# A change to a kernel

A Trainium2 kernel in raw Bass. Each change is traced through the code before it is run; then its result is given, and at the end why.

## The inputs

From the reference program:

~~~python
kernel_name = 'mk_audio_tower_d4_tok_audfeat512_r4_ff4e6c'
~~~

The reference program's inputs, by name, type and shape:

~~~text
x: float32 [16, 375, 128]
L0_tok_W: float32 [128, 640]
L0_tok_b: float32 [128]
L0_attn_w_qkv: float32 [1536, 128]
L0_attn_u_qkv: float32 [128]
L0_attn_sigma_qkv: float32 []
L0_attn_w_out: float32 [128, 512]
L0_attn_b_out: float32 [128]
L0_attn_u_out: float32 [512]
L0_attn_sigma_out: float32 []
L0_attn_temperature: float32 []
L0_ffn_weight: float32 [128, 128]
L1_attn_Wq: float32 [128, 128]
L1_attn_bq: float32 [128]
L1_attn_Wk: float32 [128, 128]
L1_attn_bk: float32 [128]
L1_attn_Wv: float32 [128, 128]
L1_attn_bv: float32 [128]
L1_attn_Wo: float32 [128, 128]
L1_attn_bo: float32 [128]
L1_attn_gamma: float32 [128]
L1_attn_beta: float32 [128]
L1_ffn_Wg: float32 [128, 8]
L1_ffn_W: float32 [8, 128, 512]
L1_ffn_V: float32 [8, 128, 512]
L1_ffn_W2: float32 [8, 512, 128]
L2_attn_w_q_u: float32 [128, 512]
L2_attn_w_k_u: float32 [128, 512]
L2_attn_w_v_u: float32 [128, 512]
L2_attn_w_q_c: float32 [128, 512]
L2_attn_w_k_c: float32 [128, 512]
L2_attn_w_v_c: float32 [128, 512]
L2_attn_w_out: float32 [512, 128]
L2_ffn_gamma: float32 [128]
L2_ffn_beta: float32 [128]
L2_ffn_Wd: float32 [64, 128, 128]
L2_ffn_spline_bases: float32 [64, 128, 16]
L2_ffn_spline_slopes: float32 [64, 128, 16]
L2_ffn_Wu: float32 [64, 128, 128]
L2_ffn_scale: float32 [64]
L3_attn_Wq: float32 [128, 128]
L3_attn_Wk: float32 [128, 128]
L3_attn_Wv: float32 [128, 128]
L3_attn_gn_weight: float32 [128]
L3_attn_gn_bias: float32 [128]
L3_ffn_router_w: float32 [128, 8]
L3_ffn_router_b: float32 [8]
L3_ffn_gate_up_proj: float32 [8, 128, 512]
L3_ffn_gate_up_proj_bias: float32 [8, 512]
L3_ffn_down_proj: float32 [8, 256, 128]
L3_ffn_down_proj_bias: float32 [8, 128]
~~~

## The kernel

This version passes the check below. Parts that the changes do not touch are left out, as marked.

~~~python
from contextlib import ExitStack
import numpy as np
import concourse.bass as bass
from concourse import mybir
F32 = mybir.dt.float32
BF16 = mybir.dt.bfloat16
I32 = mybir.dt.int32
U32 = mybir.dt.uint32
U8 = mybir.dt.uint8
ALU = mybir.AluOpType
ACT = mybir.ActivationFunctionType
AX = mybir.AxisListType
P = 128
NB = 16
TIN = 375
# ... lines 16 to 23 left out
EPS = 1e-5
# ... lines 25 to 28 left out
    def sb(name, shape, dt=F32):
        return ctx.enter_context(nc.sbuf_tensor(f"{prefix}_{name}", shape, dt))
# ... lines 31 to 49 left out
def tdnn_stage(nc, chip, dram):
    with ExitStack() as ctx:
        sb, sem = open_stage(nc, ctx, "tdnn")
        xT = sb("xT", [P, NB * TIN])
        wT = sb("wT", [P, TAPS, P])
        bias = sb("bias", [P, 1])
# ... lines 56 to 61 left out
        ROWS = NB // 4
        @block.sync
        def _(sp):
            sp.dma_start(wT[:, :, :], dram["tok_wT"]).then_inc(w_in, 16)
            sp.dma_start(bias[:, :], dram["tok_b"]).then_inc(w_in, 16)
            for q in range(4):
                part = slice(q * ROWS * TIN, (q + 1) * ROWS * TIN)
                sp.dma_start(xT[:, part], dram["xT"][:, part]).then_inc(x_in[q], 16)
# ... lines 70 to 89 left out
        def _(act):
            act.wait_ge(w_in, 32)
            act.preload_act_table(ACT.Exp)
            act.sem_inc(bank_free, 2)
            with act.Fori(0, NB // 2) as i:
                for j in range(2):
                    act.wait_ge(conv_done, 2 * i + j + 1)
                    nc.scalar.activation(chip.hT[:, 2 * i + j, 0:T], chip.bank[j][:, 0:T], ACT.Relu,
                                         bias=bias[:, 0:1]).then_inc(bank_free, 1)
# ... lines 99 to 103 left out
def norm_stage(nc, chip, name, src, dst, gamma=None, beta=None, add_to=None, centre=None, average=None, on_sync=None, between=None):
    with ExitStack() as ctx:
        sb, sem = open_stage(nc, ctx, name)
        W = 2 * CH
        N = NTOK // W
# ... lines 109 to 148 left out
        def _(act):
# ... lines 150 to 158 left out
            for n in range(N):
# ... lines 160 to 164 left out
                nc.scalar.activation(rstd[:, n % 2, :].rearrange("p (k c) -> p k c", k=2), var, ACT.Ln,
                                     bias=chip.eps[:, 0:1]).then_inc(logged, 1)
                act.wait_ge(logged, n + 1)
                nc.scalar.activation(rstd[:, n % 2, :], rstd[:, n % 2, :], ACT.Exp, scale=-0.5).then_inc(rooted, 1)
            act.preload_act_table(ACT.Exp)
        @block.vector
        def _(dve):
            for n in range(N):
# ... lines 173 to 176 left out
                part = dst[:, cols].rearrange("p (k c) -> p k c", k=2)
                root = rstd[:, n % 2, :].rearrange("p (k c) -> p k c", k=2)
                if add_to is None:
                    nc.vector.tensor_tensor(part, cen[n % 3], root, ALU.mult).then_inc(scaled, 1)
                else:
                    nc.vector.scalar_tensor_tensor(out=part, in0=cen[n % 3], scalar=gamma, in1=root, op0=ALU.mult,
# ... lines 183 to 187 left out
DH = 64
# ... lines 189 to 192 left out
def spectral_stage(nc, chip, dram):
    with ExitStack() as ctx:
        sb, sem = open_stage(nc, ctx, "sn")
# ... lines 196 to 207 left out
        part = sb("part", [P, 2])
# ... lines 209 to 242 left out
        def _(dve):
# ... lines 244 to 270 left out
            nc.vector.tensor_tensor(part[:, :], ratio[:, :], inv[:, :], ALU.mult).then_inc(dve_step, 1)
            dve.wait_ge(dve_step, 13)
            nc.vector.tensor_tensor(inv[:, :], part[:, :], root[:, :], ALU.add).then_inc(dve_step, 1)
# ... lines 274 to 277 left out
            nc.vector.tensor_tensor(part[:, 0:1], root[:, 0:1], temp[:, :], ALU.mult).then_inc(dve_step, 1)
            dve.wait_ge(dve_step, 16)
            nc.vector.tensor_scalar(chip.a0_wT[:, 0:INNER], chip.a0_wT[:, 0:INNER], part[:, 0:1], None,
# ... lines 281 to 291 left out
def attention0_stage(nc, chip, dram):
    with ExitStack() as ctx:
        sb, sem = open_stage(nc, ctx, "at0")
        RING = 6
# ... lines 296 to 320 left out
        S, TB = chip.pairs[0:2], chip.pairs[2]
# ... lines 322 to 326 left out
        def there(i, kind, off):
            return kind == "mid" or 0 <= i + off < NB
        def offset(name):
            return 1 if name in NEXT else -1 if name == "y" else 0
        def in_row(i):
            return [m for m in NAMES if there(i, "edge", offset(m))]
# ... lines 333 to 357 left out
        def _(pool):
# ... lines 359 to 361 left out
            def row(i, kind, par):
                for d in range(HALVES):
                    for k in range(2):
                        s = (2 * d + k - 2) % PSTEPS
                        back = 0 if d >= 1 else -1
                        if there(i, kind, back):
                            n = PSTEPS * (i + back) + s
                            pool.wait_ge(inv_done, n + 1)
                            for e in range(2):
                                prow = probs[:, s % RING, e, 0:T]
                                ins = nc.gpsimd.tensor_scalar(prow, prow, inverse[:, s % RING, e:e + 1], 1.0, ALU.mult,
                                                              ALU.mult)
                            ins.then_inc(probs_done, 1)
# ... lines 375 to 379 left out
        def _(pe):
            pe.wait_ge(pads, 1)
            def misc(i, kind, par, name):
                if not there(i, kind, offset(name)):
# ... lines 384 to 403 left out
            def scores(i, kind, s):
# ... lines 405 to 409 left out
                for e in range(2):
                    at = slice(DH * e, DH * e + DH)
                    mm = nc.tensor.matmul(S[s % 2][:, e, 0:T], qT[at, hp, t * P:(t + 1) * P], kT[at, hp, 0:T])
# ... lines 413 to 415 left out
            def turn(i, kind, d, k):
                s, back = late(d, k)
                if not there(i, kind, back):
# ... lines 419 to 423 left out
                for e in range(2):
                    for j in range(QT):
                        mm = nc.tensor.transpose(TB[:, e, j * P:(j + 1) * P], probs[:, s % RING, e, j * P:(j + 1) * P],
                                                 chip.ident[:, :])
                mm.then_inc(turned, 1)
            def weigh(i, kind, hp, back):
                if not there(i, kind, back):
# ... lines 431 to 445 left out
            def row(i, kind, par):
                for d in range(HALVES):
                    if there(i, kind, 0):
# ... lines 449 to 460 left out
        def _(act):
            def keep(i, kind, name):
                if name == "y" or not there(i, kind, offset(name)):
# ... lines 464 to 472 left out
            def exponent(i, s):
                for e in range(2):
# ... lines 475 to 477 left out
                    nc.scalar.activation(prow, prow, ACT.Exp, scale=-1.0, bias=negmax[:, s % RING, e:e + 1],
                                         accum_out=rowsum[:, s % RING, e:e + 1]).then_inc(exp_done, 1)
            def row(i, kind, par):
                for d in range(HALVES):
                    if there(i, kind, 0):
                        exponent(i, 2 * d)
                    keep(i, kind, MISC[d][0])
                    if there(i, kind, 0):
                        exponent(i, 2 * d + 1)
                    if d in PV_AT and there(i, kind, 0 if d >= 4 else -1):
# ... lines 488 to 495 left out
        def _(dve):
            def mask(i, s):
# ... lines 498 to 501 left out
                dve.sem_inc(scores_seen, 1)
# ... lines 503 to 506 left out
            def invert(i, kind, d, k):
                s = (2 * d + k - 2) % PSTEPS
                back = 0 if d >= 1 else -1
                if not there(i, kind, back):
# ... lines 511 to 514 left out
            def keep_turned(i, kind, d, k):
                s, back = late(d, k)
                if not there(i, kind, back):
# ... lines 518 to 523 left out
                nc.vector.tensor_copy(probsT[:, hp % 2, :, :, t * P:(t + 1) * P],
                                      TB[:, :, 0:TP].rearrange("p e (j q) -> p e j q", j=QT)).then_inc(turned_out, 1)
            def row(i, kind, par):
                for d in range(HALVES):
                    if there(i, kind, 0):
# ... lines 529 to 531 left out
                    if there(i, kind, 0):
                        mask(i, 2 * d + 1)
                    invert(i, kind, d, 1)
                    if d == 3 and there(i, kind, -1):
# ... lines 536 to 542 left out
def fp8_stage(nc, chip, dram, xn):
    with ExitStack() as ctx:
        sb, sem = open_stage(nc, ctx, "fp8")
# ... lines 546 to 552 left out
        scale = sb("scale", [P, 2])
# ... lines 554 to 584 left out
        def _(dve):
# ... lines 586 to 597 left out
            nc.vector.tensor_scalar(scale[:, :], inv[:, :], FP8_MAX, None, ALU.mult).then_inc(step, 1)
            dve.wait_ge(step, 3)
            nc.vector.reciprocal(unscale[:, :], scale[:, :]).then_inc(step, 1)
# ... lines 601 to 615 left out
            quantise(wq[:, :], chip.f0_w[:, :], scale[:, 1:2], t[:, 0, 0:P], m[:, 0, 0:P], w_ready, 0).then_inc(w_ready, 1)
# ... lines 617 to 624 left out
            for g in range(PIECES):
                cols = slice(g * W, (g + 1) * W)
                quantise(q[:, cols], xn[:, cols], scale[:, 0:1], t[:, g % 2, :], m[:, g % 2, :], step,
# ... lines 628 to 639 left out
def attention1_stage(nc, chip, dram, xn):
    with ExitStack() as ctx:
        sb, sem = open_stage(nc, ctx, "at1")
# ... lines 643 to 683 left out
        def there(i, kind, off):
            return kind == "mid" or 0 <= i + off < NB
        def in_row(i, kind):
            return [m for m in MISC if there(i, kind, OFFSET[m])]
# ... lines 688 to 709 left out
        def _(pool):
# ... lines 711 to 719 left out
            def row(i, kind, par):
# ... lines 721 to 723 left out
                if there(i, kind, 1):
# ... lines 725 to 737 left out
        def _(sp):
            def row(i, kind, par):
                if there(i, kind, -2):
# ... lines 741 to 748 left out
                if there(i, kind, 1):
# ... lines 750 to 765 left out
                if there(i, kind, -1):
# ... lines 767 to 778 left out
        def _(pe):
            pe.wait_ge(pads, 6)
            def turn(source, at):
                return nc.tensor.transpose(M[:, at * P:(at + 1) * P], source, chip.ident[:, :])
            def field(par, t, b, which):
                return qk[:, par, t, b, which, :, :].rearrange("p g c -> p (g c)")
            def misc(i, kind, par, name):
                if not there(i, kind, OFFSET[name]):
# ... lines 787 to 815 left out
            def direct(i, kind, par, s):
# ... lines 817 to 824 left out
                for e, g in enumerate(groups):
                    at = slice(32 * g, 32 * g + 32)
                    mm = nc.tensor.matmul(PAIR[2 * s % 3][:, e, 0:T], qT[at, par, b, t * P:(t + 1) * P],
                                          kT[at, par, b, 0:T])
                mm.then_inc(direct_done, 1)
            def turned(i, kind, par, s):
# ... lines 831 to 842 left out
                for e, g in enumerate(groups):
                    at = slice(32 * g, 32 * g + 32)
                    mm = nc.tensor.matmul(PAIR[(2 * s + 1) % 3][0:n, e, 0:T],
                                          kT[at, par if back == 0 else 1 - par, b, t * P:t * P + n], qmax[at, b, 0:T])
# ... lines 847 to 858 left out
            def row(i, kind, par):
                for s in range(STEPS):
                    if there(i, kind, 0):
# ... lines 862 to 864 left out
                    if s == 4 and there(i, kind, -1):
                        weigh(i, kind, par, 0)
                    if s == 10 and there(i, kind, -1):
                        weigh(i, kind, par, 1)
                    if there(i, kind, lagged(s)[2]):
# ... lines 870 to 874 left out
        def _(act):
            act.wait_ge(pads, 6)
            def keep(i, kind, par, name):
                if name not in ("q0", "q1", "k0", "k1", "max0", "max1", "ctx") or not there(i, kind, OFFSET[name]):
# ... lines 879 to 905 left out
            def row(i, kind, par):
                for s in range(STEPS):
                    for name in at_step(s)[:1]:
                        keep(i, kind, par, name)
                    if s == 4 and there(i, kind, -1):
                        keep_out(i, kind, 0)
                    if s == 10 and there(i, kind, -1):
                        keep_out(i, kind, 1)
                    if there(i, kind, lagged(s)[2]):
# ... lines 915 to 919 left out
        def _(dve):
            dve.wait_ge(pads, 6)
            def keep(i, kind, par, name):
                if name[:3] not in ("pro", "out", "y") or not there(i, kind, OFFSET[name]):
# ... lines 924 to 953 left out
            def row(i, kind, par):
                for s in range(STEPS):
                    if there(i, kind, 0):
# ... lines 957 to 962 left out
        sb, sem = open_stage(nc, ctx, name)
# ... lines 964 to 971 left out
QGELU = 1.702
PARTS = 3
# ... lines 974 to 979 left out
def dispatch_stage(nc, chip, name, xn, w_router, b_router, moe):
    with ExitStack() as ctx:
        sb, sem = open_stage(nc, ctx, name)
# ... lines 983 to 1001 left out
        before = sb("before", [P, PARTS])
# ... lines 1003 to 1066 left out
        def _(dve):
            at = [0]
            def then(ins):
                at[0] += 1
                ins.then_inc(step, 1)
                dve.wait_ge(step, at[0])
# ... lines 1073 to 1087 left out
            assert at[0] == ONE_DONE
# ... lines 1089 to 1092 left out
            assert at[0] == SCAN_DONE
# ... lines 1094 to 1116 left out
            assert at[0] == DIAG_DONE
            then(nc.vector.tensor_tensor(moe.weight[1][:, :], moe.weight[1][:, :], moe.weight[0][:, :], ALU.mult))
            first = at[0]
# ... lines 1120 to 1131 left out
def routed_stage(nc, chip, name, moe, F, biased):
    with ExitStack() as ctx:
        sb, sem = open_stage(nc, ctx, name)
        R = 4
# ... lines 1136 to 1165 left out
        y_done = sem("y_done")
        y_kept = sem("y_kept")
# ... lines 1168 to 1174 left out
        TB, TH, Y, CB = chip.bank[4], chip.bank[5], chip.bank[6], chip.bank[7]
# ... lines 1176 to 1207 left out
        def _(sp):
# ... lines 1209 to 1217 left out
            for n in range(MOE_BLOCKS + OUT_LAG):
                if n + R - 1 < MOE_BLOCKS:
                    load(n + R - 1)
                if n >= OUT_LAG:
                    m = n - OUT_LAG
                    sp.wait_ge(y_kept, m + 1)
                    sp.dma_start(chip.part_y[part_of(m)][rows_of(m), :], y[:, m % R, :]).then_inc(stored[m % R], 16)
        @block.tensor
        def _(pe):
            def turn(n):
# ... lines 1228 to 1230 left out
                nc.tensor.transpose(TB[:, 0:P], xs[:, n % R, :], chip.ident[:, :]).then_inc(turned, 1)
            def finish(n, expert):
                pe.wait_ge(hT_ready, n + 1)
                if n >= 1:
                    pe.wait_ge(y_kept, n)
                for f in range(F):
                    down = (chip.f3_wd if biased else chip.f1_w2)[:, bass.ds(expert, 1), f, :]
                    mm = nc.tensor.matmul(Y[:, 0:P], hT[:, n % 2, f * P:(f + 1) * P], down, start=(f == 0),
                                          stop=(f == F - 1))
                mm.then_inc(y_done, 1)
# ... lines 1241 to 1281 left out
        def _(act):
            act.preload_act_table(ACT.Silu)
            def keep_x(n):
# ... lines 1285 to 1287 left out
                nc.scalar.activation(xT[:, n % 2, :], TB[:, 0:P], ACT.Copy).then_inc(xT_ready, 1)
            def keep_hidden(n):
                act.wait_ge(hid_turned, n + 1)
                if n >= 2:
                    act.wait_ge(y_done, n - 1)
                nc.scalar.activation(hT[:, n % 2, :], TH[:, 0:W], ACT.Copy).then_inc(hT_ready, 1)
            def bend(n):
                if n >= 2:
                    act.wait_ge(hid_done, n - 1)
                if biased:
                    act.wait_ge(lin_done, n + 1)
                    nc.scalar.activation(silu[:, n % 2, :], lin[:, n % 2, 0:W], ACT.Silu,
                                         scale=QGELU).then_inc(silu_done, 1)
# ... lines 1301 to 1315 left out
        def _(dve):
            def keep_y(n, expert):
                dve.wait_ge(y_done, n + 1)
                if n >= R:
                    dve.wait_ge(stored[n % R], 16 * (n // R))
                if biased:
                    nc.vector.tensor_tensor(y[:, n % R, :], Y[:, 0:P], chip.f3_bdown[:, bass.ds(expert, 1), :].rearrange("p a c -> p (a c)"),
                                            ALU.add).then_inc(y_kept, 1)
                else:
                    nc.vector.tensor_copy(y[:, n % R, :], Y[:, 0:P]).then_inc(y_kept, 1)
# ... lines 1326 to 1405 left out
    chip.a2_w = {n: later("a2_" + n, [P, INNER]) for n in ("qu", "ku", "vu", "qc", "kc", "vc")}
    chip.a2_wo = later("a2_wo", [P, PAIRS, P])
    chip.look_mask = later("look_mask", [P, 2, P])
    chip.past_mask = later("past_mask", [P, 2, P])
    chip.future = later("future", [P, 2, P])
def attention2_stage(nc, chip, dram):
    with ExitStack() as ctx:
        sb, sem = open_stage(nc, ctx, "at2")
        NPAIR = NB * PAIRS
        STEPS = NPAIR * QT
        RING = 6
# ... lines 1417 to 1476 left out
        def part(p, t, N):
# ... lines 1478 to 1486 left out
        def _(pe):
# ... lines 1488 to 1514 left out
            for s in range(FIRST, LAST):
# ... lines 1516 to 1566 left out
                if turn_of(s):
# ... lines 1568 to 1573 left out
                    for e in range(2):
                        for j in range(u + 1):
                            mm = nc.tensor.transpose(ST[:, e, base + j * P:base + (j + 1) * P],
                                                     part(q, u, TP)[:, e, j * P:(j + 1) * P], chip.ident[:, :])
# ... lines 1578 to 1582 left out
        def _(act):
# ... lines 1584 to 1588 left out
            for s in range(FIRST, LAST):
                p, t = divmod(s, QT)
                if 0 <= s < STEPS:
# ... lines 1592 to 1594 left out
                    nc.scalar.activation(both[:, p % 2, t, :, near(t):CH], RAW[:, :, near(t):CH], ACT.Tanh,
                                         scale=0.5 * SCALE2).then_inc(look_bent, 1)
# ... lines 1597 to 1600 left out
                if 0 <= r < STEPS:
                    q, u = divmod(r, QT)
                    for e in range(2):
                        act.wait_ge(max_done, 2 * r + e + 1)
                        prow = part(q, u, (u + 1) * P)[:, e, :]
                        nc.scalar.activation(prow, prow, ACT.Exp, scale=-1.0, bias=negmax[:, r % RING, e:e + 1],
                                             accum_out=rowsum[:, r % RING, e:e + 1]).then_inc(exp_done, 1)
                r = s - 1
                if 0 <= r < STEPS:
# ... lines 1610 to 1613 left out
                    nc.scalar.activation(bent[:, r % 2, :, 0:(u + 1) * P], SU[:, :, 0:(u + 1) * P], ACT.Tanh,
                                         scale=-1.0).then_inc(tanh_done, 1)
# ... lines 1616 to 1619 left out
        def _(dve):
# ... lines 1621 to 1634 left out
            for s in range(FIRST, LAST):
# ... lines 1636 to 1643 left out
                if 0 <= r < STEPS:
                    q, u = divmod(r, QT)
                    N = (u + 1) * P
# ... lines 1647 to 1650 left out
                    dve.sem_inc(sc_seen, 1)
                    for e in range(2):
                        nc.vector.tensor_tensor_reduce(part(q, u, N)[:, e, :], ST[:, e, 0:N], bent[:, r % 2, e, 0:N],
# ... lines 1654 to 1671 left out
                if 0 <= r < STEPS:
                    u = r % QT
                    N = (u + 1) * P
# ... lines 1675 to 1684 left out
        def _(pool):
            for s in range(0, LAST):
# ... lines 1687 to 1692 left out
                if 0 <= r < STEPS:
                    q, u = divmod(r, QT)
                    pool.wait_ge(inv_done, r + 1)
                    for e in range(2):
                        prow = part(q, u, (u + 1) * P)[:, e, :]
                        ins = nc.gpsimd.tensor_scalar(prow, prow, inverse[:, r % RING, e:e + 1], 1.0, ALU.mult, ALU.mult)
                    ins.then_inc(probs_done, 1)
# ... lines 1700 to 1715 left out
def key_xpos_stage(nc, chip, kx):
    with ExitStack() as ctx:
        sb, sem = open_stage(nc, ctx, "kx")
        part = sb("part", [P, 2, TP])
# ... lines 1720 to 1735 left out
        def _(dve):
            dve.sem_inc(swapped, 2)
            with dve.Fori(0, NB // 2) as i:
                for j in range(2):
                    row = kx[:, bass.ds(2 * i + j, 1), :]
                    dve.wait_ge(done, 2 * i + j + 1)
                    nc.vector.tensor_tensor(part[:, j, :], A[j][:, 0:TP], chip.xcos[:, :], ALU.mult)
                    nc.vector.tensor_tensor(row, B[j][:, 0:TP], chip.xsin[:, :], ALU.mult).then_inc(swapped, 1)
                    dve.wait_ge(swapped, 2 * i + j + 3)
                    nc.vector.tensor_tensor(row, row, part[:, j, :], ALU.add).then_inc(added, 1)
def retention_stage(nc, chip, kx):
    with ExitStack() as ctx:
        sb, sem = open_stage(nc, ctx, "ret")
        GROUPS = 4
        part = sb("part", [P, 2, TP])
# ... lines 1751 to 1778 left out
        h_done = sem("h_done")
        block = ctx.enter_context(nc.Block())
        S = chip.psum[:, 0:GROUPS, :]
# ... lines 1782 to 1866 left out
        def _(act):
            act.preload_act_table(ACT.Silu)
            act.wait_ge(zeroed, 1)
            for b in range(NB):
                if b >= 2:
                    act.wait_ge(scores_done, QT * (b - 1))
                nc.scalar.activation(kT[:, b % 2, :], kx[:, b, :], ACT.Identity, scale=chip.a3_gnw[:, 0:1],
                                     bias=chip.a3_gnb[:, 0:1]).then_inc(k_ready, 1)
# ... lines 1875 to 1879 left out
                nc.scalar.activation(vdec[:, 0:2, :], VK[:, 0:2 * P].rearrange(per_tile, t=2), ACT.Copy,
                                     scale=chip.to_end[:, 0:1])
                nc.scalar.activation(vdec[:, 2, :], VK[:, 0:P], ACT.Copy, scale=chip.to_end[:, 1:2]).then_inc(v_ready, 1)
# ... lines 1883 to 1889 left out
                nc.scalar.activation(qpar[:, b % 2, 0, :], qs[:, b % 2, :], ACT.Copy, scale=chip.parity[:, 0:1])
                nc.scalar.activation(qpar[:, b % 2, 1, :], qs[:, b % 2, :], ACT.Copy,
                                     scale=chip.parity[:, 1:2]).then_inc(q_par, 1)
            act.preload_act_table(ACT.Exp)
        @block.vector
        def _(dve):
            def rotate(b):
                dve.wait_ge(q_done, b + 1)
                nc.vector.tensor_tensor(part[:, 0, :], QA[:, 0:TP], chip.xcos[:, :], ALU.mult).then_inc(q_rot, 1)
                nc.vector.tensor_tensor(part[:, 1, :], QB[:, 0:TP], chip.xsin[:, :], ALU.mult).then_inc(q_rot, 1)
# ... lines 1900 to 1902 left out
                nc.vector.tensor_tensor(q[:, b % 2, :], part[:, 0, :], part[:, 1, :], ALU.add).then_inc(q_rot, 1)
# ... lines 1904 to 1915 left out
            def finish(b):
# ... lines 1917 to 1920 left out
                nc.vector.scalar_tensor_tensor(out=hrow, in0=summed[:, :], scalar=0.0, in1=hrow, op0=ALU.max,
                                               op1=ALU.add).then_inc(h_done, 1)
# ... lines 1923 to 1933 left out
TILES = 64
CLUSTERS = 8
PER_CLUSTER = TILES // CLUSTERS
GRID = 16
ROW = 2 * P + 2 * GRID + 1
# ... lines 1939 to 1941 left out
def tile_norm_stage(nc, chip, src, dst, twice):
    with ExitStack() as ctx:
        sb, sem = open_stage(nc, ctx, "ln6")
        W = 2 * CH
        N = NTOK // W
# ... lines 1947 to 1996 left out
        def _(act):
# ... lines 1998 to 2005 left out
            for n in range(N):
# ... lines 2007 to 2011 left out
                nc.scalar.activation(rstd[:, n % 2, :].rearrange("p (k c) -> p k c", k=2), var, ACT.Ln,
                                     bias=chip.eps[:, 0:1]).then_inc(logged, 1)
                nc.scalar.activation(rstd2[:, n % 2, :].rearrange("p (k c) -> p k c", k=2), var, ACT.Ln,
                                     bias=chip.eps_squared[:, 0:1], scale=1.0 + EPS).then_inc(logged_twice, 1)
                act.wait_ge(logged, n + 1)
                nc.scalar.activation(rstd[:, n % 2, :], rstd[:, n % 2, :], ACT.Exp, scale=-0.5).then_inc(rooted, 1)
                act.wait_ge(logged_twice, n + 1)
                nc.scalar.activation(rstd2[:, n % 2, :], rstd2[:, n % 2, :], ACT.Exp,
                                     scale=-0.5).then_inc(rooted_twice, 1)
# ... lines 2021 to 2069 left out
def sort_stage(nc, chip, dram):
    with ExitStack() as ctx:
        sb, sem = open_stage(nc, ctx, "sort")
# ... lines 2073 to 2134 left out
        def _(dve):
            at = [0]
            def then(ins):
                at[0] += 1
                ins.then_inc(step, 1)
                dve.wait_ge(step, at[0])
# ... lines 2141 to 2157 left out
            assert at[0] == 6
# ... lines 2159 to 2166 left out
            assert at[0] == 11
# ... lines 2168 to 2171 left out
            assert at[0] == 15
            for g in range(RBANKS):
                tiles = slice(g * RB, (g + 1) * RB)
                dve.wait_ge(ranked, g + 1)
                nc.vector.tensor_tensor(key[:, tiles, :].rearrange("p n t -> p t n"),
                                        chip.bank[g][:, :].rearrange("p (t n) -> p t n", t=TILES),
                                        one[:, :, tiles], ALU.mult).then_inc(placed, 1)
            dve.wait_ge(placed, RBANKS)
            then(nc.vector.tensor_reduce(posf[:, :], key[:, :, :], AX.X, ALU.add))
            then(nc.vector.tensor_copy(chip.token_row[:, :], posf[:, :]))
            dve.wait_ge(spread, 1)
            then(nc.vector.tensor_scalar(chip.table_row[:, :], chip.bank[7][:, 0:P], float(P * P), chip.index[:, 0:1],
                                         ALU.mult, ALU.add))
CLEAR_ROWS = 8 * P
def scatter_stage(nc, chip, dram):
    with ExitStack() as ctx:
        sb, sem = open_stage(nc, ctx, "scat")
        xtok = sb("xtok", [P, NTILE, P])
        turned = sem("turned")
        kept = sem("kept")
        stored = sem("stored")
        block = ctx.enter_context(nc.Block())
        PER = CH // P
        @block.tensor
        def _(pe):
            for b in range(NTILE // PER):
                if b >= 8:
                    pe.wait_ge(kept, b - 7)
                for k in range(PER):
                    n = b * PER + k
                    mm = nc.tensor.transpose(chip.bank[b % 8][:, k * P:(k + 1) * P],
                                             chip.xf_flat[:, n * P:(n + 1) * P], chip.ident[:, :])
                mm.then_inc(turned, 1)
        @block.scalar
        def _(act):
            for b in range(NTILE // PER):
                act.wait_ge(turned, b + 1)
                nc.scalar.activation(xtok[:, b * PER:(b + 1) * PER, :],
                                     chip.bank[b % 8][:, :].rearrange("p (n c) -> p n c", n=PER),
                                     ACT.Copy).then_inc(kept, 1)
        @block.gpsimd
        def _(pool):
            pool.wait_ge(chip.cleared, chip.clear_count)
            for n in range(NTILE):
                pool.wait_ge(kept, n // PER + 1)
                nc.gpsimd.indirect_dma_start(
                    chip.sorted_x, bass.IndirectOffsetOnAxis(ap=chip.token_row[:, n:n + 1], axis=0),
                    xtok[:, n, :], None).then_inc(stored, 16)
            pool.wait_ge(stored, 16 * NTILE)
# ... lines 2221 to 2234 stand in the diff
        turned = sem("turned")
        xsT_ready = sem("xsT_ready")
        h_done = sem("h_done")
        hn_ready = sem("hn_ready")
        line_done = sem("line_done")
        dve_line = sem("dve_line")
        part_done = sem("part_done")
        y_done = sem("y_done")
# ... lines 2243 to 2249 stand in the diff
        NACT = 9
        ORDER = list(range(NACT, GRID)) + list(range(1, NACT))
        @block.sync
        def _(sp):
            for k in range(R):
                sp.dma_start(xs[:, k, :], chip.sorted_x[k * P:(k + 1) * P, :]).then_inc(xs_in[k], 16)
            def store(i, k):
                n = R * i + k
                sp.wait_ge(y_kept, n + 3)
                sp.dma_start(chip.sorted_y[bass.ds(n * P, P), :], y[:, k, :]).then_inc(stored[k], 16)
            with sp.Fori(0, LOOPS - 1) as i:
                for k in range(R):
                    sp.wait_ge(turned, R * i + k + 1)
                    sp.dma_start(xs[:, k, :], chip.sorted_x[bass.ds((R * i + R + k) * P, P), :]).then_inc(xs_in[k], 16)
                    store(i, k)
            for k in range(R):
                store(LOOPS - 1, k)
            for k in range(R):
                sp.wait_ge(stored[k], 16 * LOOPS + 16)
        @block.gpsimd
        def _(pool):
            pool.wait_ge(chip.spl_kept, 16)
            for n in range(NBLK):
                if n >= R:
                    pool.wait_ge(y_kept, n - R + 3)
                nc.gpsimd.indirect_dma_start(
                    table[:, n % R, :], None, dram["tile_rows"],
                    bass.IndirectOffsetOnAxis(ap=chip.table_row[:, n:n + 1], axis=0)).then_inc(table_in[n % R], 16)
                nc.gpsimd.indirect_dma_start(
                    coef[:, n % R, :], None, chip.coef_rows,
                    bass.IndirectOffsetOnAxis(ap=chip.table_row[:, n:n + 1], axis=0)).then_inc(table_in[n % R], 16)
        def ahead(i, k):
            return (i, k + 1) if k + 1 < R else (i + 1, 0)
        def over_rings(eng, ring):
            ring(0, "first")
            with eng.Fori(1, LOOPS - 1) as i:
                ring(i, "mid")
            ring(LOOPS - 1, "last")
        def there(k, kind):
# ... lines 2289 to 2295 stand in the diff
                pe.wait_ge(xsT_ready, n + 1)
                nc.tensor.transpose(TB[:, 0:P], xs[:, k, :], chip.ident[:, :]).then_inc(turned, 1)
# ... lines 2298 to 2324 stand in the diff
            def keep_input(i, k):
                act.wait_ge(turned, R * i + k + 1)
                nc.scalar.activation(xsT[:, k % 2, :], TB[:, 0:P], ACT.Copy).then_inc(xsT_ready, 1)
# ... lines 2328 to 2385 stand in the diff
    with ExitStack() as ctx:
        sb, sem = open_stage(nc, ctx, "uns")
        ytok = sb("ytok", [P, NTILE, P])
        fetched = [sem(f"fetched{k}") for k in range(NCH)]
        turned = sem("turned")
        residual = sem("residual")
        added = sem("added")
        block = ctx.enter_context(nc.Block())
        PER = CH // P
        @block.gpsimd
        def _(pool):
            for n in range(NTILE):
                nc.gpsimd.indirect_dma_start(
                    ytok[:, n, :], None, chip.sorted_y,
                    bass.IndirectOffsetOnAxis(ap=chip.token_row[:, n:n + 1], axis=0)).then_inc(fetched[n // PER], 16)
        @block.tensor
        def _(pe):
            for b in range(NCH):
                pe.wait_ge(fetched[b], 16 * PER)
                if b >= 8:
                    pe.wait_ge(added, b - 7)
                for k in range(PER):
                    mm = nc.tensor.transpose(chip.bank[b % 8][:, k * P:(k + 1) * P], ytok[:, b * PER + k, :],
                                             chip.ident[:, :])
                mm.then_inc(turned, 1)
        @block.vector
        def _(dve):
            nc.vector.tensor_tensor(h, h, xn, ALU.add).then_inc(residual, 1)
            dve.wait_ge(residual, 1)
            for b in range(NCH):
                cols = slice(b * CH, (b + 1) * CH)
                dve.wait_ge(turned, b + 1)
                nc.vector.tensor_tensor(h[:, cols], chip.bank[b % 8][:, :], h[:, cols], ALU.add).then_inc(added, 1)
def tiles_layer(nc, chip, dram, h, xn):
    with ExitStack() as ctx:
        chip.sorted_x = chip.scratch_x
        chip.sorted_y = chip.scratch_y
        chip.token_row = ctx.enter_context(nc.sbuf_tensor("token_row", [P, NTILE], U32))
        chip.table_row = ctx.enter_context(nc.sbuf_tensor("table_row", [P, P], U32))
        with ExitStack() as front:
            chip.xfT = front.enter_context(nc.sbuf_tensor("xfT", [P, NB, TP], F32))
            chip.xf_flat = chip.xfT[:, :, :].rearrange("p b t -> p (b t)")
            with ExitStack() as signs:
                chip.in_sigs = signs.enter_context(nc.sbuf_tensor("in_sigs", [P, NTOK], BF16))
                chip.sigs = signs.enter_context(nc.sbuf_tensor("sigs", [P, SIGS], BF16))
# ... lines 2431 to 2440 left out
def declare_resident(chip, resident):
    chip.shut = resident("shut", [P, 2 * P + T])
    chip.ones_row = resident("ones_row", [1, P])
    chip.f0_w = resident("f0_w", [P, P])
    chip.a1_w = resident("a1_w", [P, RPT, 3, D1])
    chip.a1_b = resident("a1_b", [P, RPT, 3, D1])
    chip.a1_wo = resident("a1_wo", [P, P])
    chip.a1_bo = resident("a1_bo", [P, 1])
    chip.a1_gamma = resident("a1_gamma", [P, 1])
    chip.a1_beta = resident("a1_beta", [P, 1])
    chip.minus_g = resident("minus_g", [P, GRID])
    chip.tile_bias32 = resident("tile_bias32", [1, PER_BANK * SIGS])
    chip.eps_squared = resident("eps_squared", [P, 1])
    chip.expert_rank = resident("expert_rank", [P, E8])
    chip.not_before32 = resident("not_before32", [P, P])
    chip.multiples = resident("multiples", [P, NTILE])
    chip.index = resident("index", [P, 1])
    chip.part_first = resident("part_first", [P, PARTS * E8])
    chip.part_base = resident("part_base", [P, 2, PARTS * E8])
    chip.part_shift = resident("part_shift", [P, 2])
    chip.f1_wg = resident("f1_wg", [P, E8])
    chip.f3_wr = resident("f3_wr", [P, E8])
    chip.f3_br = resident("f3_br", [P, E8])
    chip.moe = chip.ctx.enter_context(chip.nc.sbuf_tensor("moe", [P, 3, E8, 512], F32))
    chip.f1_w, chip.f1_v = chip.moe[:, 0], chip.moe[:, 1]
    chip.f1_w2 = chip.moe[:, 2].rearrange("p e (f n) -> p e f n", f=4)
    chip.f3_gate, chip.f3_up = chip.moe[:, 0, :, 0:256], chip.moe[:, 0, :, 256:512]
    chip.f3_blin, chip.f3_bdown = chip.moe[:, 2], chip.moe[:, 1, :, 256:384]
    chip.f3_wd = chip.moe[:, 1, :, 0:256].rearrange("p e (f n) -> p e f n", f=2)
def declare_layer0(chip, resident):
    chip.a0_wT = resident("a0_wT", [P, 3 * INNER])
    chip.a0_w = resident("a0_w", [P, 3 * INNER // P, P])
    chip.a0_u = resident("a0_u", [P, 1])
    chip.a0_woT = resident("a0_woT", [P, INNER // P, P])
    chip.a0_wo = resident("a0_wo", [P, INNER])
    chip.a0_uo = resident("a0_uo", [P, INNER // P])
    chip.a0_sigma = resident("a0_sigma", [P, 2])
    chip.a0_temp = resident("a0_temp", [P, 1])
    chip.a0_bo = resident("a0_bo", [P, 1])
def declare_layer3(chip, later):
    chip.f2_gamma = later("f2_gamma", [P, 1])
    chip.f2_beta = later("f2_beta", [P, 1])
    chip.ones_col = later("ones_col", [P, 1])
    chip.a3_wk = later("a3_wk", [P, 2, P])
    chip.a3_wq = later("a3_wq", [P, 2, P])
    chip.a3_wv = later("a3_wv", [P, P])
    chip.a3_gnw = later("a3_gnw", [P, 1])
    chip.a3_gnb = later("a3_gnb", [P, 1])
    chip.xcos = later("xcos", [P, TP])
    chip.xsin = later("xsin", [P, TP])
    chip.from_start = later("from_start", [P, TP])
    chip.to_end = later("to_end", [P, 2])
    chip.parity = later("parity", [P, 2])
    chip.own_block = later("own_block", [P, P])
    chip.decay = later("decay", [P, P])
    chip.group_centre = later("group_centre", [P, P])
    chip.group_average = later("group_average", [P, P])
def load_tile_constants(nc, sp, chip, dram):
    rows = dram["tile_rows"].rearrange("(t p) c -> p t c", p=P)
    sp.dma_start(chip.spl_raw[:, :, :], rows[:, :, 2 * P:2 * P + 2 * GRID]).then_inc(chip.spl_raw_in, 16)
# ... lines 2501 to 2503 left out
def make_tile_constants(nc, dve, chip, n):
    base, slope = chip.spl_raw[:, :, 0:GRID], chip.spl_raw[:, :, GRID:2 * GRID]
    dslope, dicept = chip.spl_coef[:, :, 0:GRID], chip.spl_coef[:, :, GRID:2 * GRID]
    made = chip.spl_made
    if n == 2:
        dve.wait_ge(chip.spl_raw_in, 16)
        nc.vector.tensor_tensor(dslope, slope, chip.minus_g[:, :].unsqueeze(1).broadcast_to([P, TILES, GRID]),
                                ALU.mult).then_inc(made, 1)
    if n == 3:
        dve.wait_ge(made, 1)
        nc.vector.tensor_tensor(base, dslope, base, ALU.add).then_inc(made, 1)
        nc.vector.tensor_scalar(slope, slope, float(GRID), None, ALU.mult).then_inc(made, 1)
    if n == 4:
        dve.wait_ge(made, 3)
        nc.vector.tensor_copy(dslope[:, :, 0:1], slope[:, :, 0:1]).then_inc(made, 1)
        nc.vector.tensor_tensor(dslope[:, :, 1:GRID], slope[:, :, 1:GRID], slope[:, :, 0:GRID - 1],
                                ALU.subtract).then_inc(made, 1)
    if n == 5:
        nc.vector.tensor_copy(dicept[:, :, 0:1], base[:, :, 0:1]).then_inc(made, 1)
        nc.vector.tensor_tensor(dicept[:, :, 1:GRID], base[:, :, 1:GRID], base[:, :, 0:GRID - 1],
# ... lines 2524 to 2534 left out
def run_layers(nc, chip, dram, h, xn):
    with ExitStack() as ctx:
        tiles = declare_into(nc, ctx, chip, declare_layer0)
        chip.a0_count = 16 * len(tiles)
# ... lines 2539 to 2547 left out
    with ExitStack() as ctx:
        def tile(name, shape):
            return ctx.enter_context(nc.sbuf_tensor("tile_" + name, shape, F32))
        chip.spl_raw = tile("raw", [P, TILES, 2 * GRID])
        chip.spl_coef = tile("coef", [P, TILES, 2 * GRID])
        chip.tile_wd = tile("wd", [P, TILES, P])
# ... lines 2554 to 2561 left out
        chip.a2_count = 16 * len(tiles)
        load_stage(nc, chip, dram, tiles, chip.a2_in, experts=True)
# ... lines 2564 to 2567 left out
        chip.a3_count = 16 * len(tiles)
# ... lines 2569 to 2593 left out
def load_stage(nc, chip, dram, tiles, landed, experts=False):
# ... lines 2595 to 2613 left out
def xpos_tables():
    pos = np.arange(TP, dtype=np.float32)
    chan = np.arange(0, P, 2, dtype=np.float32)
    scale = (((chan + np.float32(0.4 * P)) / np.float32(1.4 * P))[:, None] ** (pos / np.float32(512.0))[None, :])
    inv_freq = np.float32(1.0) / np.float32(10000.0) ** (np.arange(P // 2, dtype=np.float32) / np.float32(P // 2))
    angle = inv_freq[:, None] * pos[None, :]
    cos = np.repeat(np.cos(angle) * scale, 2, axis=0).astype(np.float32)
    sin = np.repeat(np.sin(angle) * scale, 2, axis=0).astype(np.float32)
    sin[0::2] *= -1
    return cos, sin
def lay_out(inputs):
# ... lines 2625 to 2654 left out
    part = np.arange(PARTS * E8)
    d["part_first"] = np.broadcast_to((part % E8 != 0).astype(np.float32), (P, PARTS * E8))
    bases = np.array([part_starts(part_blocks(sizes)) for sizes in (FIRST_PARTS, LAST_PARTS)])
    d["part_base"] = np.broadcast_to(bases[:, part // E8].astype(np.float32), (P, 2, PARTS * E8))
# ... lines 2659 to 2703 left out
    ahead = -np.concatenate([np.arange(TILES), np.arange(CLUSTERS)]).astype(np.float32)
    d["tile_bias32"] = np.tile(ahead, PER_BANK).reshape(1, PER_BANK * SIGS)
    d["minus_g"] = np.broadcast_to(-np.arange(GRID, dtype=np.float32), (P, GRID))
# ... lines 2707 to 2711 left out
def build(nc, dram, out):
    STAGE_SEMAPHORES.clear()
    with ExitStack() as ctx:
        chip = Chip()
        chip.nc, chip.ctx = nc, ctx
        chip.f1_in = ctx.enter_context(nc.semaphore("f1_in"))
        chip.a0_in = ctx.enter_context(nc.semaphore("a0_in"))
        chip.a2_in = ctx.enter_context(nc.semaphore("a2_in"))
        chip.a3_in = ctx.enter_context(nc.semaphore("a3_in"))
        chip.f3_in = ctx.enter_context(nc.semaphore("f3_in"))
        chip.cleared = ctx.enter_context(nc.semaphore("cleared"))
        chip.tile_wd_in = ctx.enter_context(nc.semaphore("tile_wd_in"))
        chip.tile_summed = ctx.enter_context(nc.semaphore("tile_summed"))
        chip.tile_sums = ctx.enter_context(nc.sbuf_tensor("tile_sums", [P, SIGS], F32))
        chip.spl_raw_in = ctx.enter_context(nc.semaphore("spl_raw_in"))
        chip.spl_made = ctx.enter_context(nc.semaphore("spl_made"))
        chip.spl_kept = ctx.enter_context(nc.semaphore("spl_kept"))
        chip.coef_rows = nc.dram_tensor("coef_rows", (TILES * P, 2 * GRID), F32, kind="Internal").ap()
        chip.scattered = [ctx.enter_context(nc.semaphore(f"scattered{h}")) for h in range(PARTS)]
        chip.fetched = [ctx.enter_context(nc.semaphore(f"fetched{g}")) for g in range(NCH)]
        chip.clear_count = 16 * (sum(PART_ROWS) + NBLK * P) // CLEAR_ROWS
        chip.hT = ctx.enter_context(nc.sbuf_tensor("hT", [P, NB, TP], F32))
# ... lines 2734 to 2782 left out
~~~

## The check

Each version is built for the chip and then run in the instruction-level simulator with its race detector on. The run must end, and the outputs must be finite and agree with the reference within bounds. A version can fail by a data race, a semaphore race, a deadlock, NaN or inf, wrong values, a read of memory that it has not written, or a refusal by the build. The simulator fills memory that was never written with NaN and refuses most reads of bytes that still belong to an earlier tile. The race detector takes semaphore waits and drains, with what follows from them, as order. Queue order serves between TensorE's matmuls and transposes, except in the row-tile case below; on another engine it does not order a compute instruction's write after an earlier compute instruction's read, whatever the distance. It also counts as data races, when nothing orders them, two engines on one PSUM bank and 32-partition quadrant, reads included; two matmuls from different row tiles of one tiling mode into one bank and quadrant; and two Pool instructions in which different Q7 cores both read or both write the same 16 partitions, the cores being counted from each operand's start partition. A wait on an engine's compute instruction covers its earlier compute instructions. Most reads of SBUF or PSUM bytes last written under another tensor's name are refused, padding included.

## Change 1, to the kernel above

~~~diff
--- before.py
+++ after.py
@@ -2221,14 +2221,14 @@
 def spline_stage(nc, chip, dram):
     with ExitStack() as ctx:
         sb, sem = open_stage(nc, ctx, "spl")
-        R = 4
+        R = 8
         xs = sb("xs", [P, R, P])
         table = sb("table", [P, R, ROW])
         xsT = sb("xsT", [P, 2, P])
-        hn = sb("hn", [P, 2, P])
+        hn = sb("hn", [P, 2, 2, P])
         coef = sb("coef", [P, R, 2 * GRID])
-        line = sb("line", [P, 2, GRID, P])
-        part = sb("part", [P, 2, GRID, P])
+        line = sb("line", [P, 2, GRID, 2, P])
+        part = sb("part", [P, 2, GRID, 2, P])
         y = sb("y", [P, R, P])
         xs_in = [sem(f"xs_in{k}") for k in range(R)]
         table_in = [sem(f"table_in{k}") for k in range(R)]
@@ -2243,7 +2243,7 @@
         y_kept = sem("y_kept")
         stored = [sem(f"stored{k}") for k in range(R)]
         block = ctx.enter_context(nc.Block())
-        TB, H, Y = chip.bank[0], chip.bank[1], chip.bank[2:4]
+        TB, H, Y = chip.bank[0], (chip.bank[1], chip.bank[4]), chip.bank[2:4]
         LOOPS = NBLK // R
         CELLS = GRID - 1
         SCL = 2 * P + 2 * GRID
@@ -2289,7 +2289,7 @@
             return k + 1 < R or kind != "last"
         @block.tensor
         def _(pe):
-            pe.sem_inc(y_done, 2)
+            pe.sem_inc(y_done, 4)
             def hidden(i, k):
                 n = R * i + k
                 pe.wait_ge(xs_in[k], 16 * i + 16)
@@ -2298,27 +2298,32 @@
                 pe.wait_ge(table_in[k], 32 * i + 32)
                 pe.wait_ge(xsT_ready, n + 2)
                 pe.wait_ge(hn_ready, n + 1)
-                nc.tensor.matmul(H[:, 0:P], table[:, k, 0:P], xsT[:, k % 2, :]).then_inc(h_done, 1)
+                nc.tensor.matmul(H[k % 2][:, 0:P], table[:, k, 0:P], xsT[:, k % 2, :]).then_inc(h_done, 1)
             def ring(i, kind):
-                for k in range(R):
-                    n = R * i + k
-                    if there(k, kind):
-                        hidden(*ahead(i, k))
-                    pe.wait_ge(y_kept, n + 1)
+                for k in range(0, R, 2):
+                    n, m, j = R * i + k, R // 2 * i + k // 2, k // 2 % 2
+                    if there(k + 1, kind):
+                        hidden(*ahead(i, k + 1))
+                        hidden(*ahead(*ahead(i, k + 1)))
+                    for e in range(2):
+                        pe.wait_ge(y_kept, n + e + 1)
                     for at, g in enumerate(ORDER):
-                        pe.wait_ge(part_done, CELLS * n + at + 1 + 2 * CELLS)
-                        nc.tensor.matmul(Y[k % 2][:, 0:P], part[:, k % 2, g, :], table[:, k, P:2 * P],
-                                         start=(at == 0), stop=False)
-                    pe.wait_ge(line_done, NACT * n + 1)
-                    nc.tensor.matmul(Y[k % 2][:, 0:P], part[:, k % 2, 0, :], table[:, k, P:2 * P], start=False,
-                                     stop=True).then_inc(y_done, 1)
+                        pe.wait_ge(part_done, CELLS * m + at + 1 + 2 * CELLS)
+                        for e in range(2):
+                            nc.tensor.matmul(Y[e][:, 0:P], part[:, j, g, e, :], table[:, k + e, P:2 * P],
+                                             start=(at == 0), stop=False)
+                    for e in range(2):
+                        pe.wait_ge(line_done, NACT * (n + e) + 1)
+                        nc.tensor.matmul(Y[e][:, 0:P], part[:, j, 0, e, :], table[:, k + e, P:2 * P], start=False,
+                                         stop=True).then_inc(y_done, 1)
             hidden(0, 0)
+            hidden(0, 1)
             over_rings(pe, ring)
         @block.scalar
         def _(act):
             act.preload_act_table(ACT.Sigmoid)
             act.sem_inc(xsT_ready, 1)
-            act.sem_inc(hn_ready, 1)
+            act.sem_inc(hn_ready, 2)
             act.sem_inc(y_kept, 2)
             for k in range(R):
                 act.sem_inc(stored[k], 16)
@@ -2328,58 +2333,68 @@
             def hidden(i, k):
                 n = R * i + k
                 act.wait_ge(h_done, n + 1)
-                act.wait_ge(part_done, CELLS * n + CELLS)
-                nc.scalar.activation(hn[:, k % 2, :], H[:, 0:P], ACT.Sigmoid).then_inc(hn_ready, 1)
+                act.wait_ge(part_done, CELLS * (R // 2 * i + k // 2) + CELLS)
+                nc.scalar.activation(hn[:, k // 2 % 2, k % 2, :], H[k % 2][:, 0:P], ACT.Sigmoid).then_inc(hn_ready, 1)
             def scale_result(i, k):
                 n = R * i + k
-                act.wait_ge(y_done, n + 3)
+                act.wait_ge(y_done, n + 5)
                 act.wait_ge(stored[k], 16 * i + 16)
                 nc.scalar.activation(y[:, k, :], Y[k % 2][:, 0:P], ACT.Copy,
                                      scale=table[:, k, SCL:SCL + 1]).then_inc(y_kept, 1)
             def ring(i, kind):
-                for k in range(R):
-                    n = R * i + k
-                    act.wait_ge(table_in[k], 32 * i + 32)
-                    act.wait_ge(hn_ready, n + 2)
-                    act.wait_ge(y_done, n + 1)
-                    act.wait_ge(part_done, CELLS * n + CELLS)
-                    for g in range(NACT):
-                        if g == NACT // 2 and there(k, kind):
-                            keep_input(*ahead(i, k))
-                        to = part if g == 0 else line
-                        nc.scalar.activation(to[:, k % 2, g, :], hn[:, k % 2, :], ACT.Identity,
-                                             scale=coef[:, k, g:g + 1],
-                                             bias=coef[:, k, GRID + g:GRID + g + 1]).then_inc(line_done, 1)
-                    if there(k, kind):
-                        hidden(*ahead(i, k))
+                for k in range(0, R, 2):
+                    n, m, j = R * i + k, R // 2 * i + k // 2, k // 2 % 2
+                    more = there(k + 1, kind)
+                    at = ahead(i, k + 1)
+                    act.wait_ge(y_done, 2 * m + 2)
+                    act.wait_ge(part_done, CELLS * m + CELLS)
+                    for e in range(2):
+                        act.wait_ge(table_in[k + e], 32 * i + 32)
+                        act.wait_ge(hn_ready, n + e + 3)
+                        for g in range(NACT):
+                            if g == NACT // 2 and more:
+                                keep_input(at[0], at[1] + e)
+                            to = part if g == 0 else line
+                            nc.scalar.activation(to[:, j, g, e, :], hn[:, j, e, :], ACT.Identity,
+                                                 scale=coef[:, k + e, g:g + 1],
+                                                 bias=coef[:, k + e, GRID + g:GRID + g + 1]).then_inc(line_done, 1)
+                    if more:
+                        hidden(*at)
+                        hidden(at[0], at[1] + 1)
                     if k > 0:
+                        scale_result(i, k - 2)
                         scale_result(i, k - 1)
                     elif kind != "first":
+                        scale_result(i - 1, R - 2)
                         scale_result(i - 1, R - 1)
             keep_input(0, 0)
             hidden(0, 0)
+            keep_input(0, 1)
+            hidden(0, 1)
             over_rings(act, ring)
+            scale_result(LOOPS - 1, R - 2)
             scale_result(LOOPS - 1, R - 1)
             act.preload_act_table(ACT.Exp)
         @block.vector
         def _(dve):
             dve.sem_inc(part_done, 2 * CELLS)
             def ring(i, kind):
-                for k in range(R):
-                    n, j = R * i + k, k % 2
-                    dve.wait_ge(table_in[k], 32 * i + 32)
-                    dve.wait_ge(hn_ready, n + 2)
-                    for g in range(NACT, GRID):
-                        ins = nc.vector.tensor_scalar(line[:, j, g, :], hn[:, j, :], coef[:, k, g:g + 1],
-                                                      coef[:, k, GRID + g:GRID + g + 1], ALU.mult, ALU.add)
-                    ins.then_inc(dve_line, 1)
-                    dve.wait_ge(y_done, n + 1)
-                    dve.wait_ge(dve_line, n + 1)
+                for k in range(0, R, 2):
+                    n, m, j = R * i + k, R // 2 * i + k // 2, k // 2 % 2
+                    for e in range(2):
+                        dve.wait_ge(table_in[k + e], 32 * i + 32)
+                        dve.wait_ge(hn_ready, n + e + 3)
+                        for g in range(NACT, GRID):
+                            ins = nc.vector.tensor_scalar(line[:, j, g, e, :], hn[:, j, e, :], coef[:, k + e, g:g + 1],
+                                                          coef[:, k + e, GRID + g:GRID + g + 1], ALU.mult, ALU.add)
+                        ins.then_inc(dve_line, 1)
+                    dve.wait_ge(y_done, 2 * m + 2)
+                    dve.wait_ge(dve_line, n + 2)
                     for g in ORDER:
                         if g < NACT:
-                            dve.wait_ge(line_done, NACT * n + g + 1)
-                        nc.vector.scalar_tensor_tensor(out=part[:, j, g, :], in0=hn[:, j, :], scalar=g / GRID,
-                                                       in1=line[:, j, g, :], op0=ALU.is_ge,
+                            dve.wait_ge(line_done, NACT * (n + 1) + g + 1)
+                        nc.vector.scalar_tensor_tensor(out=part[:, j, g, :, :], in0=hn[:, j, :, :], scalar=g / GRID,
+                                                       in1=line[:, j, g, :, :], op0=ALU.is_ge,
                                                        op1=ALU.mult).then_inc(part_done, 1)
             over_rings(dve, ring)
 def unsort_stage(nc, chip, dram, h, xn):
~~~

### Trace

1. The diff, hunk by hunk.
 - Rings: `R` 4 to 8, so `xs`, `table`, `coef`, `y`, `xs_in`, `table_in` and `stored` double. `hn`, `line` and `part` gain a pair axis of 2.
 - PSUM: `H` becomes banks 1 and 4; `TB` stays bank 0 and `Y` banks 2 and 3.
 - PE: `y_done` starts at 4; blocks go in pairs with `m = R // 2 * i + k // 2`, `j = k // 2 % 2`.
 - ACT: `hn_ready` starts at 2; lines are made per `e`, two `hidden` and two `scale_result` run per pair, and there is a second prologue input.
 - DVE: lines per `e`, then one masked multiply over both halves, so `part_done` counts 15 per pair.

2. Index algebra. With R = 8 a ring has pairs k = 0, 2, 4, 6, so m = 4i + k/2, n = 2m, and j = m % 2 because 4i is even. At k = 6, `ahead(i, 7)` is (i+1, 0), and a second `ahead` gives (i+1, 1), equal to `at[1] + 1`. `there(k + 1, kind)` is false only for k = 6 of the last ring. PE and ACT therefore agree on which blocks are prefetched.

3. Prologue. Starts: `xsT_ready` 1, `hn_ready` 2, `y_kept` 2, `y_done` 4, `part_done` 30. PE `hidden(0, 0)` needs `xsT_ready` 1 and transposes. ACT `keep_input(0, 0)` raises it to 2. The matmul then needs `hn_ready` 1, and ACT `hidden(0, 0)` needs `part_done` 15 and makes `hn_ready` 3. Block 1 follows: `xsT_ready` 2 then 3, `hn_ready` at least 2, then 4. No cycle appears here.

4. Pair 0. PE `hidden(0, 2)` needs `xsT_ready` 3, transposes, then needs 4. ACT enters with `y_done` 2, `part_done` 15 and `hn_ready` 3 all met, and reaches `keep_input(0, 2)` at g = 4 of e = 0. PE needs `hn_ready` 3 for `H[0]`, already met. `hidden(0, 3)` gets its input at g = 4 of e = 1. PE's `y_kept` waits of 1 and 2 are met by the start value.

5. Middle pair m: can PE and ACT wait on each other? PE's two prefetches precede its `y_kept` waits n+1 and n+2. Result n' leaves `y_kept` at n'+3, so those waits need both results of pair m-1. ACT makes them after `hidden` n+2 and n+3, which need `h_done` n+3, n+4 and `part_done` 15m+30, that is DVE through pair m-1. DVE pair m-1 needs `y_done` 2m, PE through pair m-3. `scale_result` needs `y_done` n'+5, exactly the closing matmul of that block in pair m-1. Every dependency points backward, so the cycle is absent. The last ring skips prefetch; the two trailing `scale_result` calls drain blocks 6 and 7.

6. Does `part_done` still protect reuse of the two-deep buffers? Pair m-2 complete means 30 + 15(m-1) = 15m+15. ACT's line writes wait `CELLS * m + CELLS`, the same number. ACT `hidden` for pair m waits the same before overwriting `hn[j]`. DVE's own line writes follow `hn_ready` 2m+3 and 2m+4, raised by ACT after that wait, so their earlier same-engine reads are ordered by semaphores and not by queue order.

7. Could ACT's reads of `hn` in pair m-2 be overtaken by its later write? DVE waits `line_done` `NACT * (n + 1) + g + 1`, whose g = 8 value is 9n+18, all eighteen lines. The g = 8 `part_done` comes after that, so the `part_done` wait covers ACT's reads.

8. `part`: pair m-2's last closing matmul leaves `y_done` at 4 + 2(m-1) = 2m+2. ACT (g = 0) and DVE both wait `2 * m + 2` before writing. PE reads cell `at` after 15m + at + 31, and g = 0 after `9 * (n + e) + 1`, the first line of each half. All these counts fit.

9. Line-to-part order on DVE: `dve_line` rises twice a pair, and `n + 2` equals 2m+2, so both halves of cells 9 to 15 are written. For g below 9, the wait lies in the e = 1 run, and it covers the earlier e = 0 line g.

10. PSUM. `H[k % 2]` for block n is rewritten after `hn_ready` n+1, which ACT's read of block n-2 raised. `TB` is rewritten after `xsT_ready` n+1, the read of block n-1. Both `Y` banks are rewritten only after both `y_kept` waits. The interleaved groups sit in banks 2 and 3; the Trainium skill's page on PSUM states that `first_mm` clears bits only in the bank written, so neither start damages the other sum. ACT may read `Y[0]` while PE closes `Y[1]`, but those are distinct banks.

11. `xsT` has two slots. The transpose of block n follows matmul n-2 on PE, and ACT waits for `turned` n+1, which covers that read.

12. DMA side. `xs[k]` is reloaded after `turned`. For hidden (i+1, 7), SP first passes `store(i, 6)`, whose result ACT makes in pair 0 of ring i+1, long before pair 4 needs the load. `table` and `coef` slot n is refilled after `y_kept` n-5, the result of n-8, which follows PE, ACT and DVE reads through `y_done`. `stored[k]` starts at 16 and reaches 16i+16 before `y[:, k]` is reused; the final count 16·LOOPS+16 holds.

13. Ring count. `LOOPS = NBLK // R` needs NBLK divisible by 8; its definition is left out. `clear_count` divides by `CLEAR_ROWS = 8 * P`, which sits well with that but does not prove it.

14. Operands. `part[:, j, g, :, :]` has two unit-stride free dims of 256 elements in all, matching `hn` and `line`; all start at partition 0, so the two SBUF inputs share a quadrant. ACT and PE operands keep 128 contiguous columns.

15. Space. The stage is now 4096 + 9248 + 1024 + 2048 + 1024 + 32768 + 32768 + 4096 = 87072 bytes, from 44048. `moe` holds 49152. Which layer tiles and token buffers are alive here is left out, so the total cannot be formed. Twelve more semaphores are also taken; how `open_stage` allocates them is left out.

16. Weighing. No semaphore count, bank or buffer lifetime in the printed lines fails. The riskiest access is the paired overwrite of `hn[j]` and `part[j]`, closed by `act.wait_ge(part_done, CELLS * (R // 2 * i + k // 2) + CELLS)` and the `y_done` waits at `2 * m + 2`. The remaining doubt is 42 KiB of extra SBUF, a refusal by the build, and behind it divisibility of NBLK. The forecast is a pass.

Verdict before the run: it passes the check (chance of passing: 75 in 100).

### Result

The version passed the check.

## Why change 1 passed

A near version deadlocked:

~~~text
DeadlockException: Deadlock detected!
simulate(): machine quiescent with 5 timeline(s) still parked — deadlock:
  Core 0: ACT waits for PE, PE waits for PL, PL waits for ACT.
  The program has branches, so an instruction said to be still to come may never run.
  Core 0: ACT is stuck at I-35365 (EventSemaphore, just before kernel.py:2338): spl_h_done (Sem177) is 4 and must be >= 5. PE I-34850 (Matmult, kernel.py:2301) would add 1, but comes 1 instruction after I-34849, where PE is stuck; 7 more instructions would add to it.
[cut]
~~~

From that version to this one (the hunks that bear on the fault; 6 others are left out):

~~~diff
--- before.py
+++ after.py
@@ -2222,5 +2222,5 @@
     with ExitStack() as ctx:
         sb, sem = open_stage(nc, ctx, "spl")
-        R = 4
+        R = 8
         xs = sb("xs", [P, R, P])
         table = sb("table", [P, R, ROW])
@@ -2345,30 +2344,28 @@
             def ring(i, kind):
                 for k in range(0, R, 2):
-                    n, m = R * i + k, 2 * i + k // 2
+                    n, m, j = R * i + k, R // 2 * i + k // 2, k // 2 % 2
                     more = there(k + 1, kind)
-                    at = (i, k + 2) if k == 0 else (i + 1, 0)
+                    at = ahead(i, k + 1)
                     act.wait_ge(y_done, 2 * m + 2)
                     act.wait_ge(part_done, CELLS * m + CELLS)
                     for e in range(2):
                         act.wait_ge(table_in[k + e], 32 * i + 32)
-                        act.wait_ge(hn_ready, n + e + 2)
+                        act.wait_ge(hn_ready, n + e + 3)
                         for g in range(NACT):
-                            if e == 0 and g == NACT // 2 and more:
-                                keep_input(*at)
+                            if g == NACT // 2 and more:
+                                keep_input(at[0], at[1] + e)
                             to = part if g == 0 else line
-                            nc.scalar.activation(to[:, k // 2, g, e, :], hn[:, k // 2, e, :], ACT.Identity,
+                            nc.scalar.activation(to[:, j, g, e, :], hn[:, j, e, :], ACT.Identity,
                                                  scale=coef[:, k + e, g:g + 1],
                                                  bias=coef[:, k + e, GRID + g:GRID + g + 1]).then_inc(line_done, 1)
                     if more:
                         hidden(*at)
-                        keep_input(at[0], at[1] + 1)
+                        hidden(at[0], at[1] + 1)
                     if k > 0:
-                        scale_result(i, 0)
-                        scale_result(i, 1)
+                        scale_result(i, k - 2)
+                        scale_result(i, k - 1)
                     elif kind != "first":
                         scale_result(i - 1, R - 2)
                         scale_result(i - 1, R - 1)
-                    if more:
-                        hidden(at[0], at[1] + 1)
             keep_input(0, 0)
             hidden(0, 0)
~~~

The tightest place is the loop ACT → PE → Pool → ACT. ACT runs `hidden(*at)` before its `scale_result` calls. That `hidden` needs `h_done`, so it needs a PE matmul behind `pe.wait_ge(table_in[k], 32 * i + 32)`. Pool issues that gather only after `pool.wait_ge(y_kept, n - R + 3)`, which is the result of block n-R.

With `R = 8`, the first gated gather is block 8 and wants `y_kept` 3, the result of block 0. ACT makes that result in pair 1 and prefetches block 8 only in pair 3. In general pair m prefetches blocks 2m+2 and 2m+3. These need results 2m-6 and 2m-5, which were made in pair m-2.

The near version kept `R = 4`. There block 4 wants `y_kept` 3 and `table_in[0]` 64. In pair 1 (k = 2), `hidden(*at)` with `at` = (1, 0) stands before `scale_result(i, 0)`, so block 0's result sits behind a wait that depends on it. The message fits: `spl_h_done` is 4 and must be 5, and ACT waits for PE, PE for PL, PL for ACT. The PE wait is likely `table_in[0]`; the cut message does not name its semaphore. The deciding rule is the code's own wait arithmetic.

On a chip. No chip run of this version is shown, and a pass in the simulator leaves that open.

The trace in hindsight. The forecast was right. Two wordings are false, and neither changes the verdict. Step 5's "The last ring skips prefetch" is too wide: by step 2, only the last pair (k = 6) of that ring skips it. Step 14's "two unit-stride free dims" is loose: the inner dim steps by 1 and the pair dim by 128, which makes one contiguous run of 256. Recounted, the pair counts in steps 5 to 9 hold, and so do the 87072 and 44048 bytes of step 15.

The deciding fact stands in step 12, "`y_kept` n-5, the result of n-8", but it was used only to show that slot reuse is safe. Step 5 followed PE, ACT and DVE and left Pool's gather out of its cycle, so the near version's three-engine loop was not closed there, and step 16 named the `hn` and `part` overwrites as the riskiest access. Nothing in the trace shows why four slots would not do.

Steps 13 and 15 rested on left-out lines (NBLK, live tensors, semaphore allocation). The pass settles that the kernel builds and that the results agree.

To carry over. When work is paired so that an engine prefetches two blocks before retiring older results, follow the cycle through the queue that refills the ring as well, and count whether the refill needs a result that the same engine makes only after the prefetch.
